# A change to a kernel

A Trainium2 kernel in raw Bass. Each change is traced through the code before it is run; then its result is given, and at the end why.

## The inputs

The reference program's inputs, by name, type and shape:

~~~text
L0_attn_x: float32 [32, 512, 256]
L0_attn_Wq: float32 [256, 256]
L0_attn_bq: float32 [256]
L0_attn_Wk: float32 [256, 256]
L0_attn_bk: float32 [256]
L0_attn_Wv: float32 [256, 256]
L0_attn_bv: float32 [256]
L0_attn_Wo: float32 [256, 256]
L0_attn_bo: float32 [256]
L0_ffn_ln_gamma: float32 [256]
L0_ffn_ln_beta: float32 [256]
L0_ffn_fc1_q: int32 [256, 1024]
L0_ffn_fc1_scales: float32 [2, 1024]
L0_ffn_fc1_bias: float32 [1024]
L0_ffn_fc2_q: int32 [1024, 256]
L0_ffn_fc2_scales: float32 [8, 256]
L0_ffn_fc2_bias: float32 [256]
~~~

## The kernel

This version passes the check below. Parts that the changes do not touch are left out, as marked.

~~~python
from contextlib import ExitStack
import concourse.bass as bass
from concourse import mybir
import numpy as np
F32 = mybir.dt.float32
F32R = mybir.dt.float32r
I32 = mybir.dt.int32
ALU = mybir.AluOpType
ACT = mybir.ActivationFunctionType
P = 128
EPS = 1e-5
class Event:
    def __init__(self, sem, per, step=1, early=0):
        self.sem, self.per, self.step, self.early = sem, per, step, early
    def done(self, instruction):
        return instruction.then_inc(self.sem, self.step)
    def value(self, batch, k):
        return (batch + self.early) * (self.per * self.step) + (k + 1) * self.step
class Waiter:
    def __init__(self, engine, i):
        self.engine, self.i, self.known = engine, i, {}
    def alone(self, event, shift=0, k=None):
        self.need(event, shift, k)
        self.engine.sem_inc(self.idle, 1)
    def need(self, event, shift=0, k=None):
        k = event.per - 1 if k is None else k
        if self.known.get((id(event), shift), -1) >= k:
            return
        self.known[(id(event), shift)] = k
        value = event.value(self.i + shift, k)
        if not isinstance(value, int) or value > 0:
            self.engine.wait_ge(event.sem, value)
def build(nc, x, wq_t, bq, wk_t, bk, wv_t, bv, wo_t, bo, gamma, beta, q1, sc1, b1, q2, sc2, b2, out):
    B, S, D = x.shape
    F = q1.shape[1]
    HEADS = 16
    HD = D // HEADS
    C = S // P
    T = D // P
    HT = HEADS // T
    FT = F // P
    HALF = P // 2
    U = C * T
    PAIRS = HT // 2
    ROWS = 6 * HD
    HV = HT // 2
    G1, G2 = sc1.shape[0], sc2.shape[0]
    SLOTS = 4
# ... lines 49 to 51 left out
    with ExitStack() as ctx:
        def sb(name, shape, dtype=F32):
# ... lines 54 to 56 left out
        def sem(name):
            return ctx.enter_context(nc.semaphore(name))
        w_hi = {n: sb(f"w{n}_hi", [P, T, D], F32R) for n in "qkvo"}
        w_lo = {n: sb(f"w{n}_lo", [P, T, D], F32R) for n in "qkvo"}
        w1_q = sb("w1_q", [P, T, F], F32R)
        w2_hi, w2_lo = sb("w2_hi", [P, FT, D], F32R), sb("w2_lo", [P, FT, D], F32R)
# ... lines 63 to 66 left out
        ones = sb("ones", [P, 1])
        table_warm = sb("table_warm", [P, 1])
# ... lines 69 to 72 left out
        scale_1 = sb("scale_1", [P, T, FT])
        bias_1 = sb("bias_1", [P, FT])
        beta_w1 = sb("beta_w1", [P, T, FT])
        bias_1in = sb("bias_1in", [P, FT])
        gamma_c, beta_c, bv_c = sb("gamma_c", [P, T]), sb("beta_c", [P, T]), sb("bv_c", [P, T])
        bias_o = sb("bias_o", [P, D])
        bias_2 = sb("bias_2", [P, D])
        x_in = sb("x_in", [P, C, D])
        xb = sb("xb", [P, C, D])
        x_hat = sb("x_hat", [P, C, D])
        xt_hi, xt_lo = sb("xt_hi", [P, T, S], F32R), sb("xt_lo", [P, T, S], F32R)
        clip = sb("clip", [P, 2, S])
        phi_q, phi_k = sb("phi_q", [P, T, S]), sb("phi_k", [P, T, S])
        qk = sb("qk", [P, T, S])
        rden_tok = sb("rden_tok", [P, T, C, HT])
        k_stack, q_stack = sb("k_stack", [ROWS, T, PAIRS, S], F32R), sb("q_stack", [ROWS, T, PAIRS, 2, S], F32R)
        k_tok = sb("k_tok", [P, C, D])
        v_pad = sb("v_pad", [P, C, HT * T // 2, 4, HD])
        probs = [sb(f"probs{n}", [P, HT, P]) for n in range(2)]
        state = sb("state", [P, 3, P])
        gt_hi, gt_lo = sb("gt_hi", [P, T, S], F32R), sb("gt_lo", [P, T, S], F32R)
        x1 = sb("x1", [P, C, D])
        hn2 = x_hat
        res = sb("res", [P, C, D])
        silu_f = sb("silu_f", [P, SLOTS, S])
        k_hi, k_lo = (silu_f[:, n * T:(n + 1) * T, :] for n in range(2))
        q_hi, q_lo = (tile_[:, :, :].rearrange("p h q -> p (h q)").rearrange("p (t s) -> p t s", t=T) for tile_ in probs)
        s_hi, s_lo = sb("s_hi", [P, FT, S], F32R), sb("s_lo", [P, FT, S], F32R)
        stats1, stats2 = sb("stats1", [P, C, 6]), sb("stats2", [P, C, 6])
        mv1, mv2 = sb("mv1", [P, C, 2]), sb("mv2", [P, C, 2])
# ... lines 103 to 118 stand in the diff
        sc = [bank(f"sc{r}") for r in range(2)]
        ring = [bank(f"ring{n}") for n in range(3)]
        RING = {"v1": 1, "ht0": 2, "ht1": 1, "f1a": 0, "f1b": 2, "f2a": 1, "f2b": 0, "f3a": 2, "f3b": 1, "rb0": 0,
                "f4a": 2, "f4b": 1, "f5a": 0, "f5b": 2, "rb1": 1, "f6a": 0, "f6b": 2, "f7a": 1, "f7b": 0,
                "xt0": 2, "xt1": 1, "k0": 0, "q0": 1, "z0": 2, "wo0": 1, "z1": 0}
        USES = list(RING)
        NEXT_USES = {"xt0", "xt1", "k0", "q0"}
        BORROWED = {"v0": state_acc, "kt0": sc[0], "kt1": sc[1], "f0a": num[0], "f0b": num[1], "wo1": num[0]}
        FFN_USES = {"ht0", "ht1", "z0", "z1"} | {f"f{j}{ab}" for j in range(FT) for ab in "ab"}
        def qk_bank(is_q, m):
            return sc[is_q] if m else ring_bank("kq"[is_q] + "0")
        DEN = slice(T * P, T * P + U * HT)
# ... lines 131 to 136 stand in the diff
            return Event(sem(name), per, **more)
        load = ev("load", 1, step=16)
        ln1_st = ev("ln1_st", 1)
# ... lines 140 to 144 left out
        xt_pe, xt_h, xt_l = ev("xt_pe", T), ev("xt_h", T), ev("xt_l", T)
        qk_pe, qk_exp, qk_clip, phi = ev("qk_pe", 2 * T), ev("qk_exp", 2 * T), ev("qk_clip", 2 * T), ev("phi", 2 * T)
# ... lines 147 to 155 left out
        VE_MASKS = [range(U), [u for u in range(U) if u not in POOL_MASKS]]
        masked = [ev(f"masked{r}", len(VE_MASKS[r])) for r in range(2)]
        copied, po_masked = ev("copied", len(POOL_MASKS)), ev("po_masked", len(POOL_MASKS))
        def need_masked(w, u, r):
            if u in VE_MASKS[r]:
                w.need(masked[r], 0, VE_MASKS[r].index(u))
# ... lines 162 to 172 left out
        F_ = dict(early=1)
        res_m, e_res = ev("res_m", 2, **F_), ev("e_res", 1, **F_)
        ht_pe, ht_h, ht_l = ev("ht_pe", T, **F_), ev("ht_h", T, **F_), ev("ht_l", T, **F_)
        f_pe = ev("f_pe", T * FT, **F_)
        f_a, f_b = ev("f_a", FT, **F_), ev("f_b", FT, **F_)
        silu, sh, sl = ev("silu", FT, **F_), ev("sh", FT, **F_), ev("sl", FT, **F_)
        z_pe, e_out = ev("z_pe", C // 2, **F_), ev("e_out", C // 2, **F_)
# ... lines 180 to 185 stand in the diff
            "v1": (v_sb, 3), "ht0": (ht_l, 0), "ht1": (ht_l, 1), "rb0": (rb_sb, 0),
            "rb1": (rb_sb, 1), "z0": (e_out, 0), "z1": (e_out, 1), "wo0": (e_x1, 0),
            "xt0": (xt_l, 0), "xt1": (xt_l, 1), "k0": (phi, 0), "q0": (phi, 1),
        } | {f"f{j}{ab}": ((f_a, f_b)["ab".index(ab)], j) for j in range(FT) for ab in "ab"}
        def batch_shift(use):
            return -1 if use in FFN_USES else 1 if use in NEXT_USES else 0
        def free_bank(w, use, present):
# ... lines 193 to 203 left out
                return
            if use == "wo1":
                w.need(attn, 0, 0)
                return
            n = USES.index(use)
            m = n - 1
            while True:
                earlier = m < 0
                other = USES[m % len(USES)]
                shift = batch_shift(other) - earlier
                exists = other in present or (earlier and not (isinstance(w.i, int) and w.i + shift >= B))
                if RING[other] == RING[use] and exists:
                    event, k = LAST_READ[other]
                    w.need(event, shift, k)
                    return
                m -= 1
        def pe_split3(e, target, pairs):
# ... lines 221 to 226 left out
        def pe_projection(e, w, n, m, s, present):
            if m:
                w.need(masked["kq".index(n)], s - 1)
            else:
                free_bank(w, n + "0", present)
            cols = slice(m * P, (m + 1) * P)
# ... lines 233 to 235 left out
        def pe_tokens(e, w, n, lhs, use, present, event):
            free_bank(w, use, present)
            for h in range(2):
                toks = slice((2 * int(use[-1]) + h) * P, (2 * int(use[-1]) + h + 1) * P)
                last = pe_split3(e, ring_bank(use)[:, h * D:(h + 1) * D], [
                    ((lhs[0][:, t, toks], lhs[1][:, t, toks]), (w_hi[n][:, t, :], w_lo[n][:, t, :])) for t in range(T)])
            event.done(last)
        def pe_transposes(e, w, src, t, use, present, event, chunk_ready=None):
            free_bank(w, use, present)
            for c in range(C):
                if chunk_ready:
# ... lines 247 to 253 stand in the diff
                w.need(xhat, 1)
                for t in range(T):
                    pe_transposes(e, w, x_hat, t, f"xt{t}", present, xt_pe)
            def ffn_in():
                for t in range(T):
                    pe_transposes(e, w, hn2, t, f"ht{t}", present, ht_pe, lambda c: w.need(e_hn2, -1, c))
            def fc1(j):
                if not Fn:
                    return
                w.need(ht_l, -1)
                cols = slice(j * P, (j + 1) * P)
                for t in range(T):
                    use = f"f{j}{'ab'[t]}"
                    free_bank(w, use, present)
                    e.matmul(ring_bank(use)[:, :], w1_q[:, t, cols], gt_hi[:, t, :], start=True, stop=False)
                    f_pe.done(e.matmul(ring_bank(use)[:, :], w1_q[:, t, cols], gt_lo[:, t, :], start=False, stop=True))
            def fc2(c):
                if not Fn:
                    return
                w.need(sh, -1)
                w.need(sl, -1)
                n, h = divmod(c, 2)
                if h == 0:
                    free_bank(w, f"z{n}", present)
                toks = slice(c * P, (c + 1) * P)
                last = pe_split3(e, ring_bank(f"z{n}")[:, h * D:(h + 1) * D], [
# ... lines 280 to 285 stand in the diff
                for h in range(2):
                    for t in range(T):
                        c = 2 * n + h
                        last = e.transpose(ring_bank(f"kt{n}")[:, (h * T + t) * P:(h * T + t + 1) * P],
                                           phi_k[:, t, c * P:(c + 1) * P], ident[:, :])
                kt_pe.done(last)
            def scores(u):
                t, c = divmod(u, C)
# ... lines 294 to 298 left out
                toks = slice(c * P, (c + 1) * P)
                for r in range(2):
                    if r and u - 1 in POOL_MASKS:
                        w.need(copied, 0, POOL_MASKS.index(u - 1))
                    elif u:
                        need_masked(w, u - 1, r)
                    for n in range(2):
                        pair = 2 * r + n
                        last = e.matmul(sc[r][:, 2 * n * P:2 * (n + 1) * P], k_stack[:, t, pair, toks],
                                        q_stack[:, t, pair, :, toks], start=True, stop=True)
                sc_pe.done(last)
            def from_state(u):
                t, c = divmod(u, C)
                if c:
                    n = t * (C - 1) + c - 1
                    w.need(snap, 0, n)
                    e.matmul(num[t][:, c * P:(c + 1) * P], state[:, n % 3, :], phi_q[:, t, c * P:(c + 1) * P],
                             start=False, stop=False, skip_group_check=True)
            def update_state(u):
                t, c = divmod(u, C)
# ... lines 319 to 326 left out
                upd_pe.done(e.matmul(state_acc[:, t * P:(t + 1) * P], k_tok[:, c, t * P:(t + 1) * P],
                                     v_pad[:, c, t * HT // 2:(t + 1) * HT // 2, 0:4:3, :],
                                     start=False, stop=True, skip_group_check=True))
            def values(u):
# ... lines 331 to 334 left out
                if c == 0 and Fn:
                    w.need(f_b, -1, 0)
                for odd in range(2):
                    for pair in range(HT // 2):
                        last = e.matmul(
                            num[t][32 * pair:32 * pair + 32, c * P:(c + 1) * P],
                            v_pad[:, c, t * HT // 2 + pair, 2 * odd:2 * odd + 2, :],
                            probs[u % 2][:, 2 * pair + odd, :],
                            start=(c == 0 and odd == 0), stop=(odd == 1), skip_group_check=True)
                av_pe.done(last)
            def denominators():
                w.need(v_sb, 0, 1)
                w.need(qkcum, 0)
                for t in range(T):
                    for c in range(C):
                        last = e.matmul(den_acc(t, c), qk[:, t, c * P:(c + 1) * P], head_one[:, :],
                                        start=(t == 0 and c == 0), stop=True, skip_group_check=True)
                den_pe.done(last)
            def spread_reciprocals(t):
                w.need(rspread, 0)
                free_bank(w, f"rb{t}", present)
                for c in range(C):
                    last = e.transpose(ring_bank(f"rb{t}")[:, c * P:(c + 1) * P],
                                       qk[:, t, c * P:(c + 1) * P], ident[:, :])
                rb_pe.done(last)
            def project_kq(m):
                if N:
# ... lines 362 to 364 left out
            def project_v(n):
                if A:
# ... lines 367 to 370 left out
            if A:
                k_transposes(0)
                k_transposes(1)
            if Fn:
                ffn_in()
            if A:
# ... lines 377 to 382 stand in the diff
            fc1(2)
            if A:
                scores(1)
                update_state(1)
                values(0)
            for u in range(2, U):
                if u < 7:
                    fc1(u + 1)
                if A and u in (2, 4):
                    spread_reciprocals(u // 2 - 1)
                if A:
                    scores(u)
                    update_state(u)
                    from_state(u - 1)
# ... lines 397 to 402 stand in the diff
                values(U - 1)
            project_kq(1)
            fc2(0)
            fc2(1)
            if A:
# ... lines 408 to 412 left out
        def half_probs(u, r):
            return probs[u % 2][:, r * HV:(r + 1) * HV, :]
        def mask_half(e, w, u, r):
# ... lines 416 to 420 left out
            masked[r].done(e.tensor_tensor(
                half_probs(u, r), sc[r][:, :].rearrange("p (h q) -> p h q", h=HV),
                causal[:, None, :].to_broadcast([P, HV, P]), ALU.mult))
        def ve_norm_x(e, w, s):
# ... lines 425 to 433 left out
            ln1_ve.done(e.tensor_scalar(ve1[:, :], mv1[:, :, 1], EPS, None, ALU.add))
        def ve_x_hat(e, w, s, c):
            w.need(ln1_r, s)
            w.need(xt_pe, s - 1)
            last = e.tensor_scalar(x_hat[:, c, :], x_in[:, c, :], mv1[:, c, 0:1], rstd1[:, c:c + 1],
                                   ALU.subtract, ALU.mult)
            if c == C - 1:
                xhat.done(last)
# ... lines 442 to 448 stand in the diff
                w.need(qk_exp, s, n)
                w.need(av_pe, s - 1, m * C + C - 1)
                dst = phi_q if is_q else phi_k
                phi.done(e.scalar_tensor_tensor(
                    out=dst[:, m, :], in0=qk_bank(is_q, m)[:, :], scalar=bias_qk1[:, 1 - is_q, m:m + 1],
                    in1=clip[:, n % 2, :], op0=ALU.add, op1=ALU.max))
            def next_features(n):
                if N:
                    features(n, 1)
            def cumulate(t, s):
                w.need(phi, s, 2 * t)
                w.need(at_h, s - 1, t)
                kcum.done(e.tensor_tensor_scan(qk[:, t, :], ones[:, 0:1].to_broadcast([P, S]), phi_k[:, t, :], 0.0,
                                               ALU.mult, ALU.add))
            def split_lo(t, s):
                w.need(e_qh, s, t)
                w.need(av_pe, s - 1)
                e_ql.done(e.tensor_tensor(q_lo[:, t, :].bitcast(F32R), phi_q[:, t, :], q_hi[:, t, :], ALU.subtract))
# ... lines 467 to 475 stand in the diff
                f_b.done(e.scalar_tensor_tensor(out=slot, in0=ring_bank(f"f{j}b")[:, :], scalar=scale_1[:, 1, j:j + 1],
                                                in1=slot, op0=ALU.mult, op1=ALU.add))
            def mask(u):
# ... lines 479 to 483 left out
            def snapshot(u):
                t, c = divmod(u, C)
# ... lines 486 to 489 left out
                if n >= 3:
                    reader_t, reader_c = divmod(n - 3, C - 1)
# ... lines 492 to 494 left out
                snap.done(e.tensor_tensor(state[:, n % 3, :], state_acc[:, t * P:(t + 1) * P], head_ones[:, :], ALU.mult))
# ... lines 496 to 498 left out
            def attention(t):
                w.need(rb_sb, 0, t)
                w.need(av_pe, 0, t * C + C - 1)
                attn.done(e.tensor_tensor(qk[:, t, :], num[t][:, :], qk[:, t, :], ALU.mult))
            def final(n):
                w.need(z_pe, -1, n)
                w.need(e_res, -1)
# ... lines 506 to 517 stand in the diff
                    ht_l.done(e.scalar_tensor_tensor(
                        out=gt_lo[:, t, :], in0=ring_bank(f"ht{t}")[:, :], scalar=gamma_c[:, t:t + 1],
                        in1=gt_hi[:, t, :].bitcast(F32), op0=ALU.mult, op1=ALU.subtract))
# ... lines 521 to 528 stand in the diff
                mask(0)
                snapshot(0)
            ffn_sum(2)
            if A:
                mask(1)
                snapshot(1)
            for u in range(2, U):
                if u < 7:
                    ffn_sum(u + 1)
                if A:
# ... lines 539 to 542 left out
                if N and u == 6:
                    for t in range(T):
                        ve_lo(e, w, ring_bank(f"xt{t}")[:, :], xt_hi, xt_lo, t, xt_h, 1, xt_l)
            if A:
                ve_lo(e, w, qk[:, 0, :], gt_hi, gt_lo, 0, at_h, 0, at_l)
            if preparation[1]:
                preparation[1]()
            next_features(0)
# ... lines 551 to 558 stand in the diff
                ve_lo(e, w, qk[:, 1, :], gt_hi, gt_lo, 1, at_h, 0, at_l)
            if N:
# ... lines 561 to 566 left out
            if Fn:
                final(0)
            if N:
                cumulate(1, 1)
            if A:
                w.need(e_xb)
                for n in range(2):
                    w.need(wo_pe, 0, n)
                    cs = slice(2 * n, 2 * n + 2)
                    e_x1.done(e.tensor_tensor(x1[:, cs, :], ring_bank(f"wo{n}")[:, :].rearrange("p (c d) -> p c d", c=2),
                                              xb[:, cs, :], ALU.add))
                w.need(e_x1)
                for c in range(C):
                    last = e.bn_stats(stats2[:, c, :], x1[:, c, :])
# ... lines 581 to 586 left out
                e.tensor_scalar(ln2_in[:, 0, :], mv2[:, :, 1], EPS, None, ALU.add)
                ln2_ve.done(e.tensor_scalar(ln2_in[:, 1, :], mv2[:, :, 1], 1.0 + EPS, EPS * EPS, ALU.mult, ALU.add))
                w.need(ln2_r, 0)
                w.need(ht_pe, -1)
                for c in range(C):
                    e_hn2.done(e.tensor_scalar(hn2[:, c, :], x1[:, c, :], mv2[:, c, 0:1], ln2_rstd[:, 1, c:c + 1],
                                               ALU.subtract, ALU.mult))
                e.tensor_scalar(res_mul[:, :], ln2_rstd[:, 0, :], 1.0, None, ALU.add)
                res_c.done(e.scalar_tensor_tensor(out=res_add[:, :], in0=mv2[:, :, 0], scalar=-1.0, in1=ln2_rstd[:, 0, :],
                                                  op0=ALU.mult, op1=ALU.mult))
            if Fn:
                final(1)
        def ac_iteration(e, i, A, Fn, N):
            w = Waiter(e, i)
            def transposed_hi(use, t, pe_event, hi, shift, event):
# ... lines 602 to 616 stand in the diff
                if not Fn:
                    return
                slot = silu_f[:, j % SLOTS, :]
                w.need(f_b, -1, j)
                silu.done(e.activation(slot, slot, ACT.Silu))
                w.need(silu, -1, j)
# ... lines 623 to 630 stand in the diff
            def q_split_hi(t, s):
                w.need(phi, s, 2 * t + 1)
                w.need(av_pe, s - 1)
                e_qh.done(e.activation(q_hi[:, t, :].bitcast(F32R), phi_q[:, t, :], ACT.Copy))
            def exponentials(t, s):
                for n in (2 * t, 2 * t + 1):
# ... lines 637 to 643 left out
                    part = clip[:, n % 2, :]
# ... lines 645 to 647 left out
                    qk_exp.done(e.activation(part, part, ACT.Exp, scale=-1.0))
            def residual(n):
                if Fn:
                    w.need(res_c, -1)
                    w.need(e_out, -2, n)
                    for c in (2 * n, 2 * n + 1):
                        last = e.activation(res[:, c, :], x1[:, c, :], ACT.Identity, bias=res_add[:, c:c + 1],
                                            scale=res_mul[:, c:c + 1])
# ... lines 656 to 662 stand in the diff
                    if c == 0:
                        w.need(av_pe, -1)
                    h = c % 2
                    v_sb.done(e.activation(
# ... lines 667 to 673 stand in the diff
                    w.need(kt_pe, 0, n)
                    w.need(upd_pe, -1)
                    kt_sb.done(e.activation(k_tok[:, 2 * n:2 * n + 2, :],
                                            ring_bank(f"kt{n}")[:, :].rearrange("p (c d) -> p c d", c=2), ACT.Copy))
            if Fn:
                for t in range(T):
                    w.need(wo_pe, -1)
# ... lines 681 to 686 stand in the diff
            ffn_scaled(2)
            if A:
                w.need(rden, 0)
                rspread.done(e.activation(qk[:, :, :].rearrange("p t (c h x) -> p (t c h) x", c=C, x=HD),
                                          rden_tok[:, :, :, :].rearrange("p t c h -> p (t c h)")[:, :, None]
                                          .to_broadcast([P, U * HT, HD]), ACT.Copy))
            ffn_silu(1)
            def reciprocals_out(t):
                if A:
                    w.need(rb_pe, 0, t)
                    rb_sb.done(e.activation(qk[:, t, :], ring_bank(f"rb{t}")[:, :], ACT.Copy))
            def copy_scores(u):
                if A and u in POOL_MASKS:
                    w.need(sc_pe, 0, u)
                    w.need(av_pe, 0, u - 2)
                    copied.done(e.activation(half_probs(u, 1), sc[1][:, :].rearrange("p (h q) -> p h q", h=HV), ACT.Copy))
            for j in range(3, FT - 1):
                ffn_scaled(j)
# ... lines 705 to 708 left out
            copy_scores(FT - 2)
            ffn_scaled(FT - 1)
            if N:
                for t in range(T):
                    w.need(v_pe, 0)
                    transposed_hi(f"xt{t}", t, xt_pe, xt_hi, 1, xt_h)
            def attention_hi(t):
                if A:
                    w.need(attn, 0, t)
                    w.need(f_pe, -1)
                    at_h.done(e.activation(gt_hi[:, t, :], qk[:, t, :], ACT.Copy))
            attention_hi(0)
            ffn_silu(FT - 2)
            ffn_silu(FT - 1)
            if N:
                e.activation(table_warm[:, 0:1], ones[:, 0:1], ACT.Exp)
                exponentials(0, 1)
            if N:
# ... lines 727 to 737 left out
        def po_iteration(e, i, A, Fn, N):
# ... lines 739 to 749 left out
            for j in range(2, FT):
                if A and j in POOL_MASKS:
                    w.need(copied, 0, POOL_MASKS.index(j))
                    po_masked.done(e.tensor_tensor(half_probs(j, 1), half_probs(j, 1),
                                                   causal[:, None, :].to_broadcast([P, HV, P]), ALU.mult))
                if A and j == FT - 2:
                    w.need(x_again, 0)
                    e_xb.done(e.tensor_tensor(xb[:, :, :], xb[:, :, :], bias_o[:, None, :].to_broadcast([P, C, D]), ALU.add))
                ffn_lo(j)
            if Fn:
                w.need(res_m, -1)
                e_res.done(e.tensor_tensor(res[:, :, :], res[:, :, :], bias_2[:, None, :].to_broadcast([P, C, D]), ALU.add))
            if N:
                for t in range(T):
                    w.need(kcum, 1, t)
                    w.need(phi, 1, 2 * t + 1)
                    qkcum.done(e.tensor_tensor(qk[:, t, :], qk[:, t, :], phi_q[:, t, :], ALU.mult))
            if A:
# ... lines 768 to 774 left out
        def sp_load_again(e, w, s, batch):
            w.need(e_x1, s - 1)
            x_again.done(e.dma_start(xb[:, :, :], x_v[batch]))
        def sp_stack(e, w, t, s):
            w.need(e_kl, s, t)
            for n, part in enumerate((k_hi, k_lo)):
                e.dma_start(k_rows[t, n], part[:, t, :]).then_inc(k_out[t].sem, 16)
            w.need(e_ql, s, t)
            for n, part in enumerate((q_hi, q_lo)):
                e.dma_start(q_rows[t, n], part[:, t, :]).then_inc(q_out[t].sem, 16)
            w.need(k_out[t], s)
            for n, part in enumerate((0, 1, 0)):
                e.dma_start(k_stack[2 * HD * n:2 * HD * (n + 1), t, :, :].bitcast(F32),
                            k_rows[t, part].rearrange("(g r) n -> r g n", g=PAIRS)).then_inc(k_in[t].sem, 16)
            w.need(q_out[t], s)
            for n, part in enumerate((0, 0, 1)):
                for odd in range(2):
                    first = HD * (2 * n + odd)
# ... lines 793 to 799 stand in the diff
                cs = slice(2 * n, 2 * n + 2)
                store.done(e.dma_start(out_v[i - 1][:, cs, :], clip[:, n, :].rearrange("p (c d) -> p c d", c=2)))
            if N2:
                sp_load(e, w, 2, i + 2)
            if N:
                for t in range(T):
# ... lines 806 to 817 stand in the diff
            iteration(e, B, False, True, False)
        def early(e, *events):
            for v in events:
# ... lines 821 to 848 stand in the diff
            sp_iteration(e, B - 2, True, True, True, False)
            sp_iteration(e, B - 1, True, True, False, False)
            sp_iteration(e, B, False, True, False, False)
            e.wait_ge(store.sem, store.value(B - 1, 1))
        @block.scalar
# ... lines 854 to 865 stand in the diff
            early(e, ht_h, silu, sh, f_a, res_m)
            e.wait_ge(p_v, 2)
            ac_iteration(e, -1, False, False, True)
# ... lines 869 to 876 stand in the diff
            for tile_, value in ((ident, 0.0), (head_ones, 1.0), (causal, 1.0), (head_one, 1.0)):
                e.memset(tile_[:], value).then_inc(p_const, 1)
            e.memset(ones[:, :], 1.0).then_inc(p_const, 1)
            e.memset(minus_half[:, :, :], -0.5).then_inc(p_const, 1)
            e.wait_ge(p_const, 6)
            n = 6
            def select(ap, compare, base, pattern, mult, fill):
                nonlocal n
                e.affine_select(out=ap, in_=ap, compare_op=compare, fill=fill, base=base, pattern=pattern,
                                channel_multiplier=mult).then_inc(p_const, 1)
                n += 1
                e.wait_ge(p_const, n)
            select(ident[:, :], ALU.not_equal, 0, [[-1, P]], 1, 1.0)
            blocks = head_ones[:, :].rearrange("p (h x) -> p h x", x=HD)
            select(blocks, ALU.is_ge, 0, [[-HD, HT], [0, HD]], 1, 0.0)
            select(blocks, ALU.is_ge, HD - 1, [[HD, HT], [0, HD]], -1, 0.0)
# ... lines 893 to 905 stand in the diff
                for n in names:
                    e.wait_ge(p_split_a, WORDER.index(n) + 1)
                    e.tensor_tensor(w_lo[n][:, :, :], stage_of(n), w_hi[n][:, :, :].bitcast(F32), ALU.subtract)\
                        .then_inc(p_split_v, 1)
            def projections():
                weights_lo("kq")
# ... lines 912 to 965 stand in the diff
           L0_ffn_fc2_q, L0_ffn_fc2_scales, L0_ffn_fc2_bias):
    import concourse.bacc as bacc
    from concourse.bass_utils import run_bass_kernel_spmd
    values = dict(zip(_INS, (
# ... lines 970 to 975 left out
    for name in _INS:
        a = np.ascontiguousarray(values[name])
        arrays[f"in_{name}"] = a
        args.append(nc.dram_tensor(f"in_{name}", a.shape, mybir.dt.from_np(a.dtype), kind="ExternalInput").ap())
    out = nc.dram_tensor("out", arrays["in_x"].shape, F32, kind="ExternalOutput").ap()
# ... lines 981 to 983 left out
~~~

## The check

Each version is built for the chip and then run in the instruction-level simulator with its race detector on. The run must end, and the outputs must be finite and agree with the reference within bounds. A version can fail by a data race, a semaphore race, a deadlock, NaN or inf, wrong values, a read of memory that it has not written, or a refusal by the build. The simulator fills memory that was never written with NaN and refuses most reads of bytes that still belong to an earlier tile.

## Change 1, to the kernel above

~~~diff
--- before.py
+++ after.py
@@ -103,16 +103,15 @@
         ve1, rstd1 = sb("ve1", [P, C]), sb("rstd1", [P, C])
         ln2_in, ln2_rstd = sb("ln2_in", [P, 2, C]), sb("ln2_rstd", [P, 2, C])
         res_mul, res_add = sb("res_mul", [P, C]), sb("res_add", [P, C])
-        stage_qkvo = {n: t for n, t in zip("qkvo", (phi_q, phi_k, k_tok, x1))}
-        half_w2 = [P, FT // 2, D]
-        def staged(ap, shape=None):
-            ap = ap.rearrange("p a n -> p (a n)")
-            return ap if shape is None else ap.rearrange("p (g n) -> p g n", n=shape[-1])
-        w1_i = [staged(probs[t][:, :, :]) for t in range(T)]
-        w2_i = [v_pad[:, 2 * n:2 * n + 2, :, :, :].rearrange("p c r a x -> p (c r a x)").rearrange("p (g n) -> p g n", n=D)
-                for n in range(2)]
-        sc2_b = [staged(silu_f[:, 2 * n:2 * n + 2, :], half_w2) for n in range(2)]
-        w2_f = [hn2, res]
+        stage_qkvo = {n: t for n, t in zip("qkvo", (phi_q, phi_k, k_tok[:, 0:T, :], k_tok[:, T:2 * T, :]))}
+        def flat(ap):
+            return ap.rearrange("p a n -> p (a n)")
+        def by_group(ap):
+            return ap.rearrange("p (g n) -> p g n", n=D)
+        w1_i = [flat(tile_[:, :, :]).bitcast(I32) for tile_ in (res, xb)]
+        w2_i = [by_group(v_pad[:, 2 * n:2 * n + 2, :, :, :].rearrange("p c r a x -> p (c r a x)")).bitcast(I32) for n in range(2)]
+        sc2_b = [x_hat, x1]
+        w2_f = [res, x1]
         k_rows, q_rows = (nc.dram_tensor(f"{n}_rows", [T, 2, P, S], F32, kind="Internal").ap() for n in "kq")
         num = [bank(f"num{t}") for t in range(T)]
         state_acc = bank("state_acc")
@@ -131,6 +130,8 @@
         def den_acc(t, c):
             n = T * P + (t * C + c) * HT
             return state_acc[:, n:n + HT]
+        def z_bank(n, A):
+            return ring_bank(f"z{n}") if A else sc[n]
         def ring_bank(use):
             return BORROWED[use] if use in BORROWED else ring[RING[use]]
         def ev(name, per, **more):
@@ -180,6 +181,7 @@
         store = ev("store", 2, step=16, **F_)
         Waiter.idle = sem("idle")
         p_const, p_bias, p_dma = sem("p_const"), sem("p_bias"), sem("p_dma")
+        p_zero, p_late = sem("p_zero"), sem("p_late")
         p_wdma = {n: sem(f"p_wdma_{n}") for n in ("k", "q", "v", "o", "1", "2")}
         p_split_a, p_split_v, p_v, p_pe = sem("p_split_a"), sem("p_split_v"), sem("p_v"), sem("p_pe")
         LAST_READ = {
@@ -247,7 +249,7 @@
                     chunk_ready(c)
                 last = e.transpose(ring_bank(use)[:, c * P:(c + 1) * P], src[:, c, t * P:(t + 1) * P], ident[:, :])
             event.done(last)
-        def pe_iteration(e, i, A, Fn, N):
+        def pe_iteration(e, i, A, Fn, N, preparation=None):
             w = Waiter(e, i)
             present = {u for u in USES if (Fn if u in FFN_USES else N if u in NEXT_USES else A)}
             def x_transposes():
@@ -280,6 +282,23 @@
                     ((s_hi[:, j, toks], s_lo[:, j, toks]), (w2_hi[:, j, :], w2_lo[:, j, :])) for j in range(FT)])
                 if h:
                     z_pe.done(last)
+            def fc2_group(j):
+                w.need(sh, -1, j)
+                w.need(sl, -1, j)
+                if j == 0:
+                    for r in range(2):
+                        w.need(masked[r], -1)
+                for c in range(C):
+                    n, h = divmod(c, 2)
+                    toks = slice(c * P, (c + 1) * P)
+                    z = z_bank(n, A)[:, h * D:(h + 1) * D]
+                    e.matmul(z, s_hi[:, j, toks], w2_hi[:, j, :], start=(j == 0 and h == 0), stop=False,
+                             skip_group_check=True)
+                    e.matmul(z, s_hi[:, j, toks], w2_lo[:, j, :], start=False, stop=False, skip_group_check=True)
+                    last = e.matmul(z, s_lo[:, j, toks], w2_hi[:, j, :], start=False, stop=(j == FT - 1),
+                                    skip_group_check=True)
+                    if j == FT - 1 and h:
+                        z_pe.done(last)
             def k_transposes(n):
                 w.need(phi, 0, 2)
                 free_bank(w, f"kt{n}", present)
@@ -377,6 +396,12 @@
                 denominators()
             fc1(0)
             fc1(1)
+            if not A and Fn:
+                for j in range(FT):
+                    if j + 2 < FT:
+                        fc1(j + 2)
+                    fc2_group(j)
+                return
             if A:
                 scores(0)
                 update_state(0)
@@ -397,6 +422,8 @@
                     values(u - 1)
                 if u == 6 and N:
                     x_transposes()
+            if preparation:
+                preparation()
             project_kq(0)
             if A:
                 from_state(U - 1)
@@ -442,7 +469,7 @@
         def ve_lo(e, w, bank_, hi, lo, t, hi_event, shift, event):
             w.need(hi_event, shift, t)
             event.done(e.tensor_tensor(lo[:, t, :], bank_, hi[:, t, :].bitcast(F32), ALU.subtract))
-        def ve_iteration(e, i, A, Fn, N, preparation=(None, None, None)):
+        def ve_iteration(e, i, A, Fn, N, preparation=(None, None)):
             w = Waiter(e, i)
             def features(n, s):
                 m, is_q = n // 2, n % 2
@@ -467,9 +494,19 @@
             def split_k_lo(t, s):
                 w.need(e_kh, s, t)
                 e_kl.done(e.tensor_tensor(k_lo[:, t, :].bitcast(F32R), phi_k[:, t, :], k_hi[:, t, :], ALU.subtract))
+            def ffn_scaled(j):
+                w.need(f_pe, -1, T * j)
+                if j >= SLOTS:
+                    w.need(sl, -1, j - SLOTS)
+                else:
+                    w.need(sl, -2)
+                f_a.done(e.tensor_scalar(silu_f[:, j % SLOTS, :], ring_bank(f"f{j}a")[:, :], scale_1[:, 0, j:j + 1],
+                                         bias_1[:, j:j + 1], ALU.mult, ALU.add))
             def ffn_sum(j):
                 if not Fn:
                     return
+                if not A and j + 1 < FT:
+                    ffn_scaled(j + 1)
                 w.need(f_a, -1, j)
                 w.need(f_pe, -1, T * j + 1)
                 slot = silu_f[:, j % SLOTS, :]
@@ -506,12 +543,10 @@
                 w.need(store, -2)
                 cs = slice(2 * n, 2 * n + 2)
                 e_out.done(e.scalar_tensor_tensor(
-                    out=clip[:, n, :], in0=ring_bank(f"z{n}")[:, :], scalar=0.5,
+                    out=clip[:, n, :], in0=z_bank(n, A)[:, :], scalar=0.5,
                     in1=res[:, cs, :].rearrange("p c d -> p (c d)"), op0=ALU.mult, op1=ALU.add))
             if N:
                 ve_norm_x(e, w, 1)
-            if preparation[0]:
-                preparation[0]()
             if Fn:
                 for t in range(T):
                     w.need(ht_h, -1, t)
@@ -521,8 +556,12 @@
             if N:
                 for c in range(C):
                     ve_x_hat(e, w, 1, c)
+            if preparation[0]:
+                preparation[0]()
             if A:
                 reciprocals()
+            if Fn and not A:
+                ffn_scaled(0)
             ffn_sum(0)
             ffn_sum(1)
             if A:
@@ -551,8 +590,6 @@
             if A:
                 attention(1)
             next_features(1)
-            if preparation[2]:
-                preparation[2]()
             if N:
                 split_k_lo(0, 1)
             if A:
@@ -602,15 +639,13 @@
                 w.need(pe_event, shift, t)
                 event.done(e.activation(hi[:, t, :], ring_bank(use)[:, :], ACT.Copy))
             def ffn_scaled(j):
-                if not Fn:
+                if not (Fn and A):
                     return
                 w.need(f_pe, -1, T * j)
                 if j >= SLOTS:
                     w.need(sl, -1, j - SLOTS)
-                elif A:
+                else:
                     w.need(k_out[j % T], 0)
-                else:
-                    w.need(sl, -2)
                 f_a.done(e.activation(silu_f[:, j % SLOTS, :], ring_bank(f"f{j}a")[:, :], ACT.Identity,
                                       bias=bias_1[:, j:j + 1], scale=scale_1[:, 0, j:j + 1]))
             def ffn_silu(j):
@@ -623,8 +658,6 @@
                 w.need(z_pe, -2)
                 sh.done(e.activation(s_hi[:, j, :], slot, ACT.Copy))
             def k_split_hi(t, s):
-                if isinstance(i, int) and i < 0:
-                    e.wait_ge(p_v, V_W1)
                 w.need(sl, s - 2)
                 w.need(phi, s, 2 * t)
                 e_kh.done(e.activation(k_hi[:, t, :].bitcast(F32R), phi_k[:, t, :], ACT.Copy))
@@ -656,7 +689,8 @@
                     res_m.done(last)
             if Fn:
                 e.activation(table_warm[:, 0:1], ones[:, 0:1], ACT.Silu)
-            residual(0)
+            if A:
+                residual(0)
             for c in range(C):
                 if A:
                     w.need(v_pe, 0, c // 2)
@@ -667,7 +701,7 @@
                         v_pad[:, c, :, 0:4:3, :],
                         ring_bank(f"v{c // 2}")[:, h * D:(h + 1) * D].rearrange("p (r a x) -> p r a x", a=2, x=HD),
                         ACT.Copy))
-                if c == 1:
+                if A and c == 1:
                     residual(1)
             if A:
                 for n in range(2):
@@ -681,6 +715,9 @@
                     w.need(ht_pe, -1, t)
                     ht_h.done(e.activation(gt_hi[:, t, :], ring_bank(f"ht{t}")[:, :], ACT.Copy,
                                            scale=gamma_c[:, t:t + 1]))
+            if not A:
+                residual(0)
+                residual(1)
             ffn_scaled(0)
             ffn_scaled(1)
             ffn_silu(0)
@@ -793,7 +830,7 @@
                     e.dma_start(q_stack[first:first + HD, t, :, odd, :].bitcast(F32),
                                 q_rows[t, part].rearrange("(g a r) n -> a r g n", g=PAIRS, a=2)[odd])\
                         .then_inc(q_in[t].sem, 16)
-        def sp_iteration(e, i, A, Fn, N, N2):
+        def sp_iteration(e, i, A, Fn, N, N2, preparation=None):
             w = Waiter(e, i)
             def sp_store(n):
                 w.need(e_out, -1, n)
@@ -806,12 +843,16 @@
                     sp_stack(e, w, t, 1)
             if Fn:
                 sp_store(0)
+            if preparation:
+                preparation()
             if N:
                 sp_load_again(e, w, 1, i + 1)
             if Fn:
                 sp_store(1)
-        def run(e, iteration):
-            iteration(e, 0, True, False, True)
+        def run(e, iteration, ffn_preparation=None, **first):
+            iteration(e, 0, True, False, True, **first)
+            if ffn_preparation:
+                ffn_preparation()
             with e.Fori(1, B - 1) as i:
                 iteration(e, i, True, True, True)
             iteration(e, B - 1, True, True, False)
@@ -821,28 +862,39 @@
                 e.sem_inc(v.sem, v.per * v.step)
         block = ctx.enter_context(nc.Block())
         WORDER = "kqvo"
-        DMAS = 8
-        V_W2, V_W1, V_BIAS_O, V_BIAS_2 = 3, 4, 5, 6
+        V_BIAS_O, V_W1, V_W2, V_BIAS_2 = 3, 4, 5, 6
         CONSTS = 6 + 6 + 1 + 1
         def stage_of(n):
             return stage_qkvo[n][:, 0:T, 0:D]
+        def per_feature(ap):
+            return ap.rearrange("(t p) -> p t", p=P)
+        def on_all(ap):
+            return ap.rearrange("(a d) -> a d", a=1).to_broadcast([P, D])
         @block.sync
         def _(e):
             e.dma_start(x_in[:, :, :], x_v[0]).then_inc(load.sem, 16)
             src = {"q": wq_t, "k": wk_t, "v": wv_t, "o": wo_t}
             for n in WORDER:
                 e.dma_start(stage_of(n), src[n].rearrange("(t p) n -> p t n", p=P)).then_inc(p_wdma[n], 16)
-            for n in range(2):
-                e.dma_start(w2_i[n].bitcast(I32), q2[n * F // 2:(n + 1) * F // 2, :].rearrange("(g p) n -> p g n", p=P))\
+            e.dma_start(bias_o[:, :], on_all(bo)).then_inc(p_dma, 16)
+            for t in range(T):
+                e.dma_start(w1_i[t], q1[t * P:(t + 1) * P, :]).then_inc(p_wdma["1"], 16)
+            for n in (1, 0):
+                e.dma_start(w2_i[n], q2[n * F // 2:(n + 1) * F // 2, :].rearrange("(g p) n -> p g n", p=P))\
                     .then_inc(p_wdma["2"], 16)
-                e.dma_start(sc2_b[n],
+                if n == 0:
+                    e.wait_ge(xt_pe.sem, xt_pe.value(0, T - 1))
+                e.dma_start(sc2_b[n][:, :, :],
                             sc2[n * FT // 2:(n + 1) * FT // 2, :].rearrange("(a g) n -> a g n", a=1)
                             .to_broadcast([P, FT // 2, D])).then_inc(p_wdma["2"], 16)
-            for t in range(T):
-                e.dma_start(w1_i[t].bitcast(I32), q1[t * P:(t + 1) * P, :]).then_inc(p_wdma["1"], 16)
             early(e, store)
             e.wait_ge(p_const, CONSTS - 1)
-            sp_iteration(e, -1, False, False, True, True)
+            e.wait_ge(p_zero, 1)
+            sp_iteration(e, -1, False, False, True, True, lambda: e.wait_ge(p_v, V_W1))
+            with nc.allow_non_contiguous_dma("small vectors of the FFN, a feature per partition"):
+                for dst, src in ((bias_1in[:, :], b1), *((scale_1[:, t, :], sc1[t]) for t in range(T))):
+                    e.dma_start(dst, per_feature(src)).then_inc(p_late, 16)
+            e.dma_start(bias_2[:, :], on_all(b2)).then_inc(p_late, 16)
             sp_iteration(e, 0, True, False, True, True)
             with e.Fori(1, B - 2) as i:
                 sp_iteration(e, i, True, True, True, True)
@@ -854,12 +906,11 @@
         def _(e):
             with nc.allow_non_contiguous_dma("small bias vectors, a feature per partition"):
                 for dst, src in ((bias_qk[:, 0, :], bq), (bias_qk[:, 1, :], bk)):
-                    e.dma_start(dst, src.rearrange("(t p) -> p t", p=P)).then_inc(p_bias, 16)
-                for dst, src in ((bv_c[:, :], bv), (beta_c[:, :], beta), (gamma_c[:, :], gamma), (bias_1in[:, :], b1),
-                                 *((scale_1[:, t, :], sc1[t]) for t in range(T))):
-                    e.dma_start(dst, src.rearrange("(t p) -> p t", p=P)).then_inc(p_dma, 16)
-            e.dma_start(bias_o[:, :], bo.rearrange("(a d) -> a d", a=1).to_broadcast([P, D])).then_inc(p_dma, 16)
-            e.dma_start(bias_2[:, :], b2.rearrange("(a d) -> a d", a=1).to_broadcast([P, D])).then_inc(p_dma, 16)
+                    e.dma_start(dst, per_feature(src)).then_inc(p_bias, 16)
+                for dst, src in ((bv_c[:, :], bv), (beta_c[:, :], beta), (gamma_c[:, :], gamma)):
+                    e.dma_start(dst, per_feature(src)).then_inc(p_dma, 16)
+            e.wait_ge(p_const, 5)
+            e.activation(table_warm[:, 0:1], ones[:, 0:1], ACT.Exp)
             for n in WORDER:
                 e.wait_ge(p_wdma[n], 16)
                 e.activation(w_hi[n][:, :, :], stage_of(n), ACT.Copy).then_inc(p_split_a, 1)
@@ -869,8 +920,7 @@
             e.wait_ge(p_const, CONSTS)
             e.wait_ge(p_v, V_W2)
             for n in range(2):
-                e.activation(w2_hi[:, n * FT // 2:(n + 1) * FT // 2, :], w2_f[n][:, :, :], ACT.Copy)\
-                    .then_inc(p_split_a, 1)
+                e.activation(w2_hi[:, n * FT // 2:(n + 1) * FT // 2, :], w2_f[n][:, :, :], ACT.Copy).then_inc(p_split_a, 1)
             run(e, ac_iteration)
         @block.gpsimd
         def _(e):
@@ -893,13 +943,14 @@
             select(head_one[:, :], ALU.is_ge, 0, [[-HD, HT]], 1, 0.0)
             select(head_one[:, :], ALU.is_ge, HD - 1, [[HD, HT]], -1, 0.0)
             select(causal[:, :], ALU.is_ge, 0, [[1, P]], -1, 0.0)
-            e.memset(q_stack[:, :, :, :, :].bitcast(F32), 0.0).then_inc(p_const, 1)
+            e.memset(q_stack[:, 0, :, :, :].bitcast(F32), 0.0).then_inc(p_const, 1)
             early(e, e_res, sl)
+            def zero_values():
+                e.wait_ge(p_v, V_W2)
+                e.memset(v_pad[:, :, :, :, :], 0.0).then_inc(p_const, 1)
             po_iteration(e, -1, False, False, True)
-            e.wait_ge(p_v, V_W2)
-            e.memset(v_pad[:, :, :, :, :], 0.0).then_inc(p_const, 1)
-            e.wait_ge(p_v, V_BIAS_O)
-            run(e, po_iteration)
+            zero_values()
+            run(e, po_iteration, lambda: e.wait_ge(p_v, V_BIAS_2))
         @block.vector
         def _(e):
             def weights_lo(names):
@@ -912,54 +963,55 @@
                 e.wait_ge(p_bias, 16 * 2)
                 e.tensor_scalar(bias_qk1[:, :, :], bias_qk[:, :, :], 1.0, None, ALU.add).then_inc(p_v, 1)
                 e.tensor_scalar(bias_qkm[:, :, :], bias_qk[:, :, :], -1.0, None, ALU.mult).then_inc(p_v, 1)
-            def ffn_weights():
-                e.wait_ge(p_wdma["2"], 16 * 4)
-                for n in range(2):
-                    last = e.scalar_tensor_tensor(out=w2_f[n][:, :, :], in0=w2_i[n].bitcast(I32), scalar=-128.0,
-                                                  in1=sc2_b[n], op0=ALU.add, op1=ALU.mult)
-                last.then_inc(p_v, 1)
-                e.wait_ge(p_wdma["1"], 16 * T)
-                for t in range(T):
-                    last = e.tensor_scalar(w1_q[:, t, :], w1_i[t].bitcast(I32), -128.0, None, ALU.add)
-                last.then_inc(p_v, 1)
+            e.memset(q_stack[:, 1, :, :, :].bitcast(F32), 0.0).then_inc(p_zero, 1)
             early(e, ht_l, f_b, e_out)
-            ve_iteration(e, -1, False, False, True, (projections, lambda: weights_lo("vo"), ffn_weights))
+            ve_iteration(e, -1, False, False, True, (projections, lambda: weights_lo("vo")))
             e.wait_ge(p_pe, 1)
             e.tensor_tensor(bias_o[:, :], num[0][:, 0:D], bias_o[:, :], ALU.add).then_inc(p_v, 1)
-            e.tensor_scalar(bias_2[:, :], bias_2[:, :], 0.5, None, ALU.mult).then_inc(p_v, 1)
-            e.wait_ge(p_pe, 2)
-            e.tensor_tensor(beta_w1[:, :, :], num[1][:, 0:T * FT].rearrange("p (t j) -> p t j", t=T), scale_1[:, :, :],
-                            ALU.mult).then_inc(p_v, 1)
-            e.wait_ge(p_v, V_BIAS_2 + 1)
-            e.tensor_tensor(beta_w1[:, 0, :], beta_w1[:, 0, :], beta_w1[:, 1, :], ALU.add).then_inc(p_v, 1)
-            e.wait_ge(p_v, V_BIAS_2 + 2)
-            e.tensor_tensor(bias_1[:, :], beta_w1[:, 0, :], bias_1in[:, :], ALU.add).then_inc(p_v, 1)
+            e.wait_ge(p_wdma["1"], 16 * T)
+            for t in range(T):
+                last = e.tensor_scalar(w1_q[:, t, :], w1_i[t], -128.0, None, ALU.add)
+            last.then_inc(p_v, 1)
+            e.wait_ge(p_wdma["2"], 16 * 4)
             for n in range(2):
-                e.wait_ge(p_split_a, len(WORDER) + 1 + n)
-                rows = slice(n * FT // 2, (n + 1) * FT // 2)
-                last = e.tensor_tensor(w2_lo[:, rows, :], w2_f[n][:, :, :], w2_hi[:, rows, :].bitcast(F32), ALU.subtract)
-            last.then_inc(p_split_v, 1)
-            run(e, ve_iteration)
+                last = e.scalar_tensor_tensor(out=w2_f[n][:, :, :], in0=w2_i[n], scalar=-128.0, in1=sc2_b[n][:, :, :], op0=ALU.add, op1=ALU.mult)
+            last.then_inc(p_v, 1)
+            def ffn_preparation():
+                e.wait_ge(p_late, 16 * 4)
+                e.tensor_scalar(bias_2[:, :], bias_2[:, :], 0.5, None, ALU.mult).then_inc(p_v, 1)
+                e.wait_ge(p_pe, 2)
+                e.tensor_tensor(beta_w1[:, :, :], num[1][:, 0:T * FT].rearrange("p (t j) -> p t j", t=T), scale_1[:, :, :],
+                                ALU.mult).then_inc(p_v, 1)
+                e.wait_ge(p_v, V_BIAS_2 + 1)
+                e.tensor_tensor(beta_w1[:, 0, :], beta_w1[:, 0, :], beta_w1[:, 1, :], ALU.add).then_inc(p_v, 1)
+                e.wait_ge(p_v, V_BIAS_2 + 2)
+                e.tensor_tensor(bias_1[:, :], beta_w1[:, 0, :], bias_1in[:, :], ALU.add).then_inc(p_v, 1)
+            def weights_2_lo():
+                for n in range(2):
+                    e.wait_ge(p_split_a, len(WORDER) + 1 + n)
+                    rows = slice(n * FT // 2, (n + 1) * FT // 2)
+                    last = e.tensor_tensor(w2_lo[:, rows, :], w2_f[n][:, :, :], w2_hi[:, rows, :].bitcast(F32), ALU.subtract)
+                last.then_inc(p_split_v, 1)
+            run(e, ve_iteration, ffn_preparation, preparation=(None, weights_2_lo))
         @block.tensor
         def _(e):
             e.wait_ge(p_const, 7)
             early(e, ht_pe, f_pe, z_pe)
-            e.wait_ge(p_split_v, 2)
-            pe_iteration(e, -1, False, False, True)
-            e.wait_ge(p_dma, 16 * DMAS)
+            pe_iteration(e, -1, False, False, True, lambda: e.wait_ge(p_split_v, 2))
+            e.wait_ge(p_dma, 16 * 4)
             for t in range(T):
                 last = e.matmul(num[0][:, 0:D], bv_c[:, t:t + 1].to_broadcast([P, P]), stage_of("o")[:, t, :],
                                 start=(t == 0), stop=(t == T - 1))
             last.then_inc(p_pe, 1)
-            e.wait_ge(p_v, V_W1)
-            for t in range(T):
-                for j in range(FT):
-                    last = e.matmul(num[1][:, t * FT + j:t * FT + j + 1], w1_q[:, t, j * P:(j + 1) * P].bitcast(F32),
-                                    beta_c[:, t:t + 1], start=True, stop=True)
-            last.then_inc(p_pe, 1)
-            e.wait_ge(p_v, V_BIAS_2 + 1)
             e.wait_ge(p_split_v, len(WORDER))
-            run(e, pe_iteration)
+            def ffn_preparation():
+                e.wait_ge(p_v, V_W1)
+                for t in range(T):
+                    for j in range(FT):
+                        last = e.matmul(num[1][:, t * FT + j:t * FT + j + 1], w1_q[:, t, j * P:(j + 1) * P].bitcast(F32),
+                                        beta_c[:, t:t + 1], start=True, stop=True)
+                last.then_inc(p_pe, 1)
+            run(e, pe_iteration, ffn_preparation)
 _INS = ["x", "wq_t", "bq", "wk_t", "bk", "wv_t", "bv", "wo_t", "bo", "gamma", "beta", "q1", "sc1", "b1", "q2", "sc2", "b2"]
 def kernel(L0_attn_x, L0_attn_Wq, L0_attn_bq, L0_attn_Wk, L0_attn_bk, L0_attn_Wv, L0_attn_bv, L0_attn_Wo, L0_attn_bo,
            L0_ffn_ln_gamma, L0_ffn_ln_beta, L0_ffn_fc1_q, L0_ffn_fc1_scales, L0_ffn_fc1_bias,
~~~

### Trace

1. Hunks, in order.
 - Staging: q, k stay in `phi_q`, `phi_k`; v, o become the halves of `k_tok`; w1 integers in `res`, `xb`; w2 integers in `v_pad`; scales in `x_hat`, `x1`; floats in `res`, `x1`.
 - `z_bank`; semaphores `p_zero`, `p_late`.
 - PE: `preparation` argument, `fc2_group`, early return when `not A and Fn`.
 - VE: `ffn_scaled` for the last iteration, `final` through `z_bank`, `projections` after `ve_x_hat`, third preparation dropped.
 - ACT: `ffn_scaled` only if `Fn and A`; the `V_W1` wait leaves `k_split_hi`; residuals later if not A.
 - SP: preparation before `sp_load_again`; `run` gains `ffn_preparation`.
 - Prologue: new `V_*` order, DMA order, split `q_stack` memset, late vectors, w2 low parts moved into iteration 0.

2. Shapes. `DEN`, T = 2 and HT = 8 fit D = 256, C = 4, S = 512, FT = 8, F = 1024. `res` and `xb` hold 4*256 = 1024 words, one row of `q1`. `v_pad[:, 2n:2n+2]` holds 2*8*4*16 = 1024 = 4 groups of 256. `x_hat` is [P,4,256], the shape of FT//2 by D. `k_tok[:, 2:4, :]` is [P,2,256]. All fit. No new SBUF tensor appears.

3. Counts. `p_v`: `projections` gives 1, 2; bias_o 3; w1 4; w2 5; bias_2 6; `beta_w1` 7, 8; bias_1 9. `V_BIAS_O, V_W1, V_W2, V_BIAS_2 = 3, 4, 5, 6` agree, as do the waits for 7 and 8. `p_dma`: bv, beta, gamma from ACT and bo from SP, 64 = `16 * 4`; only the full count is used. `p_late`: b1, two `scale_1`, b2, 64. `p_const`: 6 memsets, 6 selects, q_stack 13, v_pad 14 = CONSTS. ACT's new wait for 5 covers `ones`, the fifth memset.

4. Can the prologue deadlock? SP stops at `xt_pe.value(0, T - 1)` = 2. PE transposes need `xhat`, which needs `x_in` (issued first) and `ln1_r`. The producer of `ln1_r` is in left-out lines; `minus_half` is built on Pool and no printed ACT line makes it. `projections` now stands behind `ve_x_hat`, so an ACT producer would block on `e.wait_ge(p_v, 2)`; the printed lines point to Pool, which enters iteration -1 freely. ACT splits only wait on weight DMAs issued before SP's stop. Vector then reaches `p_v` 2, ACT proceeds, PE passes `p_split_v` 2. At the end of iteration -1 SP waits for `p_v` 4: vector needs `p_pe` 1 (PE needs `p_dma`, already issued) and w1 DMAs, already issued. Pool and ACT wait for `V_W2`, whose four DMAs are issued before SP's iteration. No cycle shows.

5. Does PE read `stage_of("o")` before its DMA lands? PE waits only for `p_dma`, but the projections consumed `xt_h`, which ACT makes in iteration -1 after `e.wait_ge(p_wdma[n], 16)` for all four names. Ordered. `k_tok` is next written by `kt_sb`, behind `kt_pe` of the same PE and behind `phi` from the vector engine, after `weights_lo("vo")`. Closed.

6. Staging reuse.
 - `x_hat`: the scale DMA follows `xt_pe`, the last reader. Vector converts before its iteration 0 rewrites `x_hat`.
 - `xb`: `x_again` follows `V_W1`, after the int reads.
 - `res`: w1 integers read first, then `w2_f[0]` written by the same engine; next writer is `residual` in iteration 1, behind `res_c`, which follows `weights_2_lo`.
 - `x1`: multiplied in place element for element; ACT's read precedes `p_split_a` 6, waited for by `weights_2_lo`, before `e_x1` writes.
 - `v_pad`: cleared after `V_W2`; ACT waits for CONSTS.
 - `silu_f` and `probs` stage nothing now, so the wait removed from `k_split_hi` guarded nothing left.

7. `q_stack`: SP waits for `p_const` 13 and `p_zero` 1 before any stack DMA. Both halves are zero first.

8. Removed PE wait for `V_BIAS_2 + 1`. It also guarded vector's read of `num[0]` for bias_o. Can iteration 0 overwrite `num[0]`? Its first writer is `values(0)`, which consumes masked probabilities made by vector in iteration 0, after that read. The wait inside `values` is left out, but masked `probs` are its operands. `num[1]` is rewritten in `ffn_preparation` after output projection consumed attention; its read by vector precedes `ht_l` of iteration 1, which `fc1` needs before `f0b`.

9. Constants for vector: the old path through `p_split_a` 5 now comes late in iteration 0. `mask(0)` reads `causal`. Scores need `q_stack`, whose DMAs follow SP's wait for `p_const` 13, after all selects. Closed. `scale_1`, `bias_1` reach ACT through `ht_l` and `f_pe` of iteration 1; Pool waits for `V_BIAS_2`. `w2_lo` precedes all `f_b` of iteration 1 on vector, hence `sh` and fc2.

10. Last iteration, i = B, A false. Vector: scaled 0, scaled 1, sum 0, scaled 2, sum 1, and so on. PE: fc1 0, 1, 2, group 0, fc1 3, group 1, fc1 4.
 - f3a (ring 2) follows f1b, released by `f_b` 1; sum 1 needs scaled 2 and so f2a. f2b (ring 0) needs `f_a` 1, done.
 - Suspicion: f4b (ring 1) needs `f_b` 3, while sum 3 first runs scaled 4. Scaled 4 waits for `f_pe` index 8, which f4a alone satisfies, and f4a needs only `f_a` 3. It also needs `sl` 0, which follows `f_b` 0. No cycle.
 - f5a needs `f_b` 2, f5b `f_a` 4, f6a `f_a` 5, f6b `f_b` 5 (sum 5 needs f6a first, available), f7a `f_b` 4, f7b `f_a` 6. Group j needs sum j, hence fc1 j+1, issued one trip earlier. Group 7 needs no further scaling because of `j + 1 < FT`.

11. `f_a` changes its incrementing engine. Vector waited for ACT's last increment in sum 7 of iteration B-1, so its own increments are ordered behind it. The read-after-write on the slot keeps `w.need(f_a, -1, j)`. Slots 0 to 3 wait for `sl` of the former batch, later ones for `sl` j-4. Both pointer scalars are fp32, and one PSUM input is legal.

12. `z_bank` uses `sc[0]`, `sc[1]`. `masked[r]` at shift -1 covers the last scores; the ACT copies of `sc[1]` were already awaited by later scores. N is false at B-1, so no projection occupies them. In each bank `start` is set only at j = 0, h = 0; the Trainium skill's PSUM page says this clears the bank's bits, so the h = 1 columns overwrite first and then accumulate. `z_pe` counts 2. `final(0)` reads `sc[0]` while PE writes `sc[1]`, another bank.

13. ACT's residuals now follow `ht_h`; both use vector results of iteration B-1, and `e_res` still gets `res_m`. No wait loops back.

14. No fault found. The riskiest access is the overwriting of `num[0]` without the old wait, closed by the masked probabilities of iteration 0; next is the `f4b` chain, closed by f4a's separate `f_pe` increment. The residual doubt lies in the left-out producer of `ln1_r`. The forecast is a pass.

Verdict before the run: it passes the check (chance of passing: 82 in 100).

### Result

The version failed with a data race.

~~~text
PsumBankConflict: PSUM bank conflict (core 0): PE WRITE(ring1) and the earlier Activation READ(ring1) both use PSUM bank 6, partitions 0-31, and nothing orders them: the earlier instruction is Activation instruction #16 and engine PE is only synchronized with Activation instructions through #12.
Prior Instruction I-317 : ACT Activation wait:S[qk_pe]>=2 out=[dt.float32@clip_set+512:[[1024, 128], [1, 512]]] in=[dt.float32@ring1_set:[[512, 128], [1, 512]], dt.float32@bias_qkm_set:[[4, 128], [1, 1]], -1, 0] func=ActivationFunctionType.Relu  update:S[qk_clip]++1
Current Instruction I-1684 :  PE Matmult out=[dt.float32@ring1_set:[[512, 128], [1, 256]]] in=[dt.float32r@wv_hi_set:[[512, 128], [1, 256]], dt.float32r@xt_hi_set+256:[[1024, 128], [1, 128]]] start_tensor_calc=True stop_tensor_calc=False tile_size=(128, 128) tile_position=(0, 0) 
~~~

## Trying a fix

The message sets PE's matmul I-1684, from `wv_hi` and `xt_hi` at offset 256, tokens 256 to 383, against I-317, Activation's Relu that reads q0 in ring1 before `qk_clip`. The matmul opens "v1" of iteration 0. PE knows Activation only through #12; the Relu is #16. For "v1", `free_bank` steps from "z1" to "wo0", present since A is true, and waits for `e_x1` of batch -1: value 0, hence no wait. Iteration -1 ran no "wo0", whose own `free_bank` would have waited for q0. Formerly `e.wait_ge(p_v, V_BIAS_2 + 1)` covered this. The change removed it, and `p_split_v` 4 comes from `preparation[1]`, before `next_features(0)`. The repair must order PE behind the `phi` of iteration -1 that reads q0. Vector's third `p_v` increment, for `bias_o`, does so at the junction and also covers its read of `num[0]`, without awaiting the late FFN work.

~~~diff
--- before.py
+++ after.py
@@ -1005,4 +1005,5 @@
             last.then_inc(p_pe, 1)
             e.wait_ge(p_split_v, len(WORDER))
+            e.wait_ge(p_v, V_BIAS_O)
             def ffn_preparation():
                 e.wait_ge(p_v, V_W1)
~~~

Vector makes `p_v` 3 after all features of iteration -1, and each feature had waited for Activation's `qk_exp`, which follows the Relu. Both readers of ring1 therefore precede "v1". The add for `bias_o` needs only `p_pe` 1, which PE has issued before the new wait, so no cycle arises and no count changes. The risk left is a second fault further on, in the postponed FFN preparation or the rebuilt last iteration; the trace of those parts found none. Chance of passing: 83 in 100.

The patched version failed with a data race.

~~~text
RaceCondition: Single-core race (core 0)
WRITE(res) without proper synchronization with prior op READ(res) which is DVE instruction #34, but this WRITE is only synchronized with DVE instructions through #29.
Prior Instruction I-1070 : DVE TensorScalarPtr wait:S[p_wdma_1]>=32 out=[dt.float32r@w1_q_set:[[2048, 128], [1, 1024]]] in=[dt.int32@res_set:[[1024, 128], [1, 1024]], -128] op0=AluOpType.add reverse0=False op1=AluOpType.bypass reverse1=False apply_transpose=False is_tensor_scalar_addr=False is_scalar_tensor_tensor=False is_tensor_tensor_scan=False negate_second_output=False 
[cut]
~~~

### A second try, on top of the first

The first fault is gone: no conflict on ring1 shows, and a second one that it hid does. The prior READ of `res`, DVE #34, is I-1070, the w1 conversion from `w1_i[0]`, the integers in `res`. The writer's line is cut. Its only printed candidate before a much later wait on `res_c` is Vector's own `scalar_tensor_tensor` into `w2_f[0]`, also `res`. Between them stands only the wait for `p_wdma["2"]`, a DMA count that does not cover the w1 conversion; DVE is synchronized with itself through #29. Trace step 6 took the shared engine for order, which the detector does not accept. The change placed both tensors in `res`. A wait for `V_W1`, carried by the second conversion, must precede the write. `x_hat`, read as scales, is rewritten only after `ln1_ve` and `ln1_r`; `x1` goes through `p_split_a` and `wo_pe`.

~~~diff
--- before.py
+++ after.py
@@ -973,4 +973,5 @@
                 last = e.tensor_scalar(w1_q[:, t, :], w1_i[t], -128.0, None, ALU.add)
             last.then_inc(p_v, 1)
+            e.wait_ge(p_v, V_W1)
             e.wait_ge(p_wdma["2"], 16 * 4)
             for n in range(2):
~~~

Vector itself issues the increment that takes `p_v` to 4 just before the wait, so the count is reached and no cycle arises. Both conversions are then complete before `res` is overwritten. Other reuses by Vector pass through another engine or a `p_v` wait. The remaining risk is a further same-engine pair in left-out lines, or a fault in the last iteration, which neither message has reached. Chance of passing: 80 in 100.

The patched version passed the check.

The run confirms both waits: neither message returns, though the second was never tested alone, and the patched version was not run on a chip. The patch cures both faults. "Value 0" is false: with two increments a batch, `e_x1` gives -1. The declaration of `e_x1` and the first lines of `free_bank` are left out; the two increments are read from its `done` calls. `V_BIAS_O` orders more than `v1` needs: PE also awaits the later features and the `bias_o` add, giving up that overlap. `free_bank` still drops its wait; it is the other place to mend.

## Why change 1 failed

The rule, from the message and the PSUM page: a PE write and an ACT read of one bank and quadrant must be ordered.

Before the change two waits gave that order, not only the one on `V_BIAS_2 + 1`. PE also waited for `V_W1` before iteration 0, and Vector gave it in `ffn_weights`, after `next_features(1)`. The change moves that PE wait behind iteration 0.

The second fault has its own rule: the detector does not take Vector's program order as completion. A Vector write over bytes that an earlier Vector instruction reads needs a wait that covers the reader, or an explicit drain. Before the change the w1 integers lay in `probs`, so no w2 float overwrote them. Only the detector reported this fault; nothing shown says whether a chip would meet it.

A chip would be exposed to the first fault: the page describes `PSUM_COLLISION` with wrong reads, and an early write would destroy the q projection (not run).

The trace in hindsight. Step 8 went wrong. It opened the right removal, "Removed PE wait for `V_BIAS_2 + 1`", but asked only about `num[0]` and `num[1]`. The other wait, PE's `V_W1` ahead of iteration 0, was never followed to the ring banks.

No step evaluated `free_bank` at i = 0, though `RING`, `USES`, `LAST_READ` and `Event.value` were all printed. The order of `weights_lo("vo")` before `next_features(0)` was printed as well.

Step 14 therefore named the wrong riskiest access. Step 6 also closed the reuse of `res` with "read first, then `w2_f[0]` written by the same engine", which is issue order only. The second run stopped on that read of `res`, and the patched version puts a wait on `p_v` there.

To carry over. When a change moves prologue waits behind the first iteration, evaluate each bank-reuse wait at i = 0: where the chosen predecessor lies in a batch that never ran and the wait vanishes, find the bank's real last reader and what still orders it. When it restages a buffer, ask the same of a reader and a writer that are both Vector compute instructions: issue order alone does not close the reuse for the detector.
